# A change to a kernel

A Trainium2 kernel in Tile for eight cores. Each change is traced through the code before it is run; then its result is given, and at the end why.

## The inputs

From the reference program:

~~~python
kernel_name = 'mk_seq_postln_d1_jaxref_r8_444841'
~~~

The reference program's inputs, by name, type and shape, before any split over the cores:

~~~text
L0_attn_x: bfloat16 [4, 1024, 128]
L0_attn_log_A_diag: bfloat16 [128, 16]
L0_attn_B_w: bfloat16 [16, 128]
L0_attn_C_w: bfloat16 [128, 16]
L0_attn_D_vec: bfloat16 [128]
L0_ffn_ln1_w: bfloat16 [128]
L0_ffn_ln1_b: bfloat16 [128]
L0_ffn_ln2_w: bfloat16 [128]
L0_ffn_ln2_b: bfloat16 [128]
L0_ffn_conv_w: bfloat16 [128, 1, 3]
L0_ffn_attn_w: bfloat16 [128, 384]
L0_ffn_proj_w: bfloat16 [128, 128]
L0_ffn_router_w: bfloat16 [128, 4]
L0_ffn_expert_wv: bfloat16 [4, 128, 1024]
L0_ffn_expert_proj: bfloat16 [4, 512, 128]
~~~

## The kernel

This version passes the check below. Parts that the changes do not touch are left out, as marked.

~~~python
import numpy as np
import concourse.bass as bass
import concourse.tile as tile
from concourse import mybir
F32 = mybir.dt.float32
BF = mybir.dt.bfloat16
ALU = mybir.AluOpType
ACTF = mybir.ActivationFunctionType
AX = mybir.AxisListType
EPS = 1e-5
FULL = 31.9
SHIFT = (14.0 * float(np.sqrt(8.0)), -34.0 * float(np.sqrt(8.0)))
S8 = float(1.0 / np.sqrt(8.0))
def input_shard_spec():
    return {"L0_attn_x": (("core_a", "core_b"), None, None)}
def _tables():
    p = np.arange(128)
    ident = np.eye(128, dtype=np.float32)
    l = np.arange(8)
    j = p // 16
    negpow = np.where(l[None] >= j[:, None], -(l[None] - j[:, None]), -1e30).astype(np.float32)
    wscale = -(7 - j)[:, None].astype(np.float32)
# ... lines 23 to 27 left out
    inv = np.concatenate([inv, inv])
    def rope(t):
        fr = t[..., None] * inv
        return [np.cos(fr).reshape(128, -1), np.sin(fr).reshape(128, -1)]
# ... lines 32 to 35 left out
    for par in (0, 1):
# ... lines 37 to 40 left out
def body(tc, ins, outs, dbg=None):
    nc = tc.nc
    cst_np, dyn_np = _tables()
    V, A, G, T, S = nc.vector, nc.scalar, nc.gpsimd, nc.tensor, nc.sync
# ... lines 45 to 47 left out
    par = pid % 2
    with (
        tc.tile_pool(name="cst", bufs=1) as cp,
        tc.tile_pool(name="work", bufs=2) as wp,
        tc.tile_pool(name="pt", bufs=6) as ppool,
        tc.tile_pool(name="big", bufs=2, space=bass.MemoryType.PSUM) as bigp,
        tc.tile_pool(name="acc", bufs=1, space=bass.MemoryType.PSUM) as accp,
        tc.tile_pool(name="mid", bufs=3, space=bass.MemoryType.PSUM) as midp,
    ):
        def sb(name, shape, dt=F32):
            return cp.tile(shape, dt, name=name)
        def big(name):
            return bigp.tile([128, 1024], F32, name=name, tag="big")
        def mid(name, dt=F32):
            return midp.tile([128, 512 if dt == F32 else 1024], dt, name=name, tag="mid")
# ... lines 63 to 102 left out
        def take(n):
            r = cst[:, o[0]:o[0] + n]
            o[0] += n
            return r
        negpow, wscale, d16, negl, d8 = take(8), take(1), take(16), take(8), take(8)
        ident_t = sb("ident", [128, 128])
        ident = ident_t[:]
        G.memset(ident, 0.0)
        G.affine_select(out=ident, in_=ident, compare_op=ALU.not_equal, fill=1.0, base=0, pattern=[[-1, 128]], channel_multiplier=1)
        identb = sb("identb", [128, 128], BF)
# ... lines 113 to 120 left out
        hT = sb("hT", [128, 1026])
        V.memset(hT[:, 0:2], 0.0)
        Vst = sb("Vst", [128, 8, 16, 32], BF)
        V.memset(Vst[:, :, :, 16:32], 1.0)
        V.tensor_copy(out=identb[:], in_=ident)
        epsc = sb("epsc", [128, 2])
        G.memset(epsc[:, 0:1], -0.5)
        heat = accp.tile([128, 512], F32, name="heat", tag="O")
        def warmup(n, w=512):
            for _ in range(n):
                T.matmul(heat[:, 0:w], warm[:, 0:128], warm[:, 0:w], start=True, stop=True)
        warmup(5)
        rep = sb("rep", [128, 2, 8, 16], BF)
        V.tensor_copy(out=rep[:, 0], in_=lA[:].unsqueeze(1).to_broadcast([128, 8, 16]))
        G.tensor_copy(out=rep[:, 1], in_=Cw[:].unsqueeze(1).to_broadcast([128, 8, 16]))
        XT = sb("XT", [128, 8, 128], BF)
        ec_ps = mid("ec_ps", BF)
        xTv = [big("xT%d" % h)[:, 0:512].bitcast(BF) for h in range(2)]
        def xt_half(h):
            for l in range(4):
                T.transpose(xTv[h][:, l * 128:(l + 1) * 128], xt[:, (4 * h + l) * 128:(4 * h + l + 1) * 128], identb[:])
            V.tensor_copy(out=XT[:, 4 * h:4 * h + 4].rearrange("p a b -> p (a b)"), in_=xTv[h][:, 0:512])
# ... lines 143 to 149 left out
        ET = sb("ET", [128, 128])
# ... lines 151 to 153 left out
        W = sb("W", [128, 128, 16])
        def make_w(q):
            V.tensor_tensor(out=W[:, 32 * q:32 * q + 32], in0=Gf[:, 32 * q:32 * q + 32].unsqueeze(2).to_broadcast([128, 32, 16]),
                            in1=d16.unsqueeze(1).to_broadcast([128, 32, 16]), op=ALU.mult)
        V.tensor_copy(out=Zb[:, 112:128], in_=pt_ps[:, 0:16])
        make_w(0)
        P32 = sb("P32", [128, 32])
        A.copy(out=P32[:], in_=pt_ps[:, 16:48])
# ... lines 162 to 171 left out
        def make_dec(q):
            A.copy(out=dec[:, 4 * q:4 * q + 4, 1:128], in_=A8[:, 4 * q:4 * q + 4].unsqueeze(2).to_broadcast([128, 4, 127]))
        A.copy(out=Bz[:, 1:129], in_=bt_ps[:, 0:128])
# ... lines 175 to 182 left out
        A.copy(out=P3[:], in_=pt_ps[:, 64:67])
        lw1, lb1 = P3[:, 1:2], P3[:, 2:3]
        CT = sb("CT", [128, 128])
        A.copy(out=CT[:], in_=ec_ps[:, 128:256])
        a2 = sb("a2", [128, 16, 8])
        G.tensor_tensor(out=a2[:], in0=E2[:].unsqueeze(2).to_broadcast([128, 16, 8]),
                        in1=negl.unsqueeze(1).to_broadcast([128, 16, 8]), op=ALU.mult)
        D1 = sb("D1", [128, 1])
        G.tensor_scalar(out=D1[:], in0=P3[:, 0:1], scalar1=1.0, scalar2=None, op0=ALU.add)
        dgf = sb("dgf", [128, 128])
        G.tensor_scalar(out=dgf[:], in0=ident, scalar1=D1[:], scalar2=None, op0=ALU.mult)
        dg = sb("dg", [128, 2, 128], BF)
        G.tensor_copy(out=dg[:, 0], in_=dgf[:])
        G.tensor_sub(out=dg[:, 1], in0=dgf[:], in1=dg[:, 0])
        A.activation(a2[:], a2[:], ACTF.Exp)
        G.tensor_tensor(out=a2[:], in0=a2[:], in1=C2.unsqueeze(2).to_broadcast([128, 16, 8]), op=ALU.mult)
        CA = sb("CA", [128, 16, 8, 8])
        def make_ca(h):
            G.tensor_tensor(out=CA[:, 8 * h:8 * h + 8].rearrange("p g l d -> p (g l) d"),
                            in0=a2[:, 8 * h:8 * h + 8].rearrange("p g l -> p (g l)").unsqueeze(2).to_broadcast([128, 64, 8]),
                            in1=d8.unsqueeze(1).to_broadcast([128, 64, 8]), op=ALU.mult)
        M = sb("M", [128, 8, 128])
        def make_m(l0):
            for l in range(l0, l0 + 4):
                A.activation(M[:, l], ET[:], ACTF.Exp, scale=negpow[:, l:l + 1])
            G.tensor_tensor(out=M[:, l0:l0 + 4], in0=M[:, l0:l0 + 4], in1=CT[:].unsqueeze(1).to_broadcast([128, 4, 128]), op=ALU.mult)
# ... lines 209 to 215 left out
        hc = sb("hc", [128, 1024])
        hcb = sb("hcb", [128, 2, 1024], BF)
        hcq = sb("hcq", [128, 4, 2, 128], BF)
        wkv = sb("wkv", [128, 384], BF)
        wq = sb("wq", [128, 256], BF)
        wq4 = wqkv[:].rearrange("d (k h t f) -> d k h t f", k=3, h=16, t=2)
        G.tensor_copy(out=wkv[:, 0:128], in_=wqkv[:, 128:256])
        G.tensor_copy(out=wkv[:, 256:384], in_=wqkv[:, 256:384])
        G.tensor_copy(out=wq[:, 0:128], in_=wqkv[:, 0:128])
        for k, dst in ((0, wq[:, 128:256]), (1, wkv[:, 128:256])):
# ... lines 226 to 228 left out
        Kst = sb("Kst", [128, 4, 1024], BF)
        Qst = sb("Qst", [128, 4, 512], BF)
        XKs = []
        for i in range(2):
            XK = sb("XK%d" % i, [128, 3, 16, 32], BF)
# ... lines 234 to 241 left out
        convf = sb("convf", [128, 3])
        G.tensor_copy(out=convf[:], in_=convw[:])
        maskb = sb("maskb", [128, 128], BF)
        G.tensor_copy(out=maskb[:].rearrange("p (t u) -> p t u", t=2), in_=dyn[:, 0:64].unsqueeze(1).to_broadcast([128, 2, 64]))
        cosk, sink = dyn[:, 128:192], dyn[:, 192:256]
        bd16, cfew = dyn[:, 256:272], dyn[:, 272:273]
        GM = sb("GM", [128, 144], BF)
        ck4 = cosk.rearrange("p (t d) -> p t d", d=8)
        sk4 = sink.rearrange("p (t d) -> p t d", d=8)
        cq4 = dyn[:, 64:96].rearrange("p (a d) -> p a d", d=8)
        sq4 = dyn[:, 96:128].rearrange("p (a d) -> p a d", d=8)
        projf = sb("projf", [128, 128])
        G.tensor_copy(out=projf[:], in_=projw[:])
        rtf = sb("rtf", [128, 4])
        G.tensor_copy(out=rtf[:], in_=rtw[:])
        ln2f = sb("ln2f", [128, 256])
        G.tensor_copy(out=ln2f[:], in_=ln2wb[:])
        PD = []
# ... lines 260 to 264 left out
        H = sb("H", [128, 16, 128])
# ... lines 266 to 268 left out
        U = []
        def ustep(q):
            U.append(mid("U%d" % q))
            for k in range(4):
                g = 4 * q + k
                T.matmul(U[q][:, k * 128:(k + 1) * 128], W[:, g * 8:(g + 1) * 8, :].rearrange("p a b -> p (a b)"), Bs, start=True, stop=True)
            V.tensor_tensor_scan(out=H[:, 4 * q:4 * q + 4].rearrange("p a b -> p (a b)"),
                                 data0=dec[:, 4 * q:4 * q + 4].rearrange("p a b -> p (a b)"),
                                 data1=U[q][:], initial=0.0, op0=ALU.mult, op1=ALU.add)
        def hca(q):
            for g in range(4 * q, 4 * q + 4):
                T.matmul(yb[g // 8][:, g % 8 * 64:g % 8 * 64 + 64], H[:, g], CA[:, g].rearrange("p l d -> p (l d)"), start=False, stop=False, skip_group_check=True)
        def skip(b):
            for l in range(8):
                for h in range(2):
                    T.matmul(yv[b][:, :, l, :], XT[:, l], dg[:, h, 64 * b:64 * b + 64], start=(l == 0 and h == 0), stop=False, skip_group_check=True)
        def inchunk(b):
            for l0 in (0, 4):
                T.matmul(yv[b][:, :, l0:l0 + 4, :], Bt, M4[:, 8 * b:8 * b + 8, l0:l0 + 4, :], start=False, stop=(l0 == 4), skip_group_check=True)
# ... lines 288 to 308 left out
        A.copy(out=ysb[:, 0:8].rearrange("p g l d -> p (g l d)"), in_=yb[0][:, 0:512])
        for l in range(8):
            V.bn_stats(out=st[:, l, 1], in_=yv[1][:, :, l, :])
        A.copy(out=ysb[:, 8:16].rearrange("p g l d -> p (g l d)"), in_=yb[1][:, 0:512])
        for l in range(8):
            V.bn_aggr(out=mv[:, l], in_=st[:, l])
        var = sb("var", [128, 2, 8])
        V.tensor_scalar(out=var[:, 0], in0=mv[:, :, 1], scalar1=1.0 + EPS, scalar2=EPS * EPS, op0=ALU.mult, op1=ALU.add)
        V.tensor_scalar(out=var[:, 1], in0=mv[:, :, 1], scalar1=EPS, scalar2=None, op0=ALU.add)
        r = sb("r", [128, 2, 8])
        A.activation(r[:], var[:], ACTF.Sqrt)
        V.reciprocal(out=r[:], in_=r[:])
        mr = sb("mr", [128, 2, 8])
        V.scalar_tensor_tensor(out=mr[:], in0=r[:], scalar=-1.0, in1=mv[:, :, 0].unsqueeze(1).to_broadcast([128, 2, 8]), op0=ALU.mult, op1=ALU.mult)
        h1 = sb("h1", [128, 8, 128])
        ysl = lambda l: ysb[:, :, l, :]
        hd8 = lambda ap: ap.rearrange("p (g d) -> p g d", d=8)
        for l in range(8):
            if l in (1, 4, 6):
                A.activation(hd8(h1[:, l]), ysl(l), ACTF.Identity, scale=r[:, 0, l:l + 1], bias=mr[:, 0, l:l + 1])
            else:
                V.tensor_scalar(out=hd8(h1[:, l]), in0=ysl(l), scalar1=mv[:, l, 0:1], scalar2=r[:, 0, l:l + 1], op0=ALU.subtract, op1=ALU.mult)
        A.activation(tab[:, 1:2], tab[:, 0:1], ACTF.Exp)
        tp = [mid("tp%d" % h) for h in range(2)]
        for l in range(8):
            T.transpose(tp[l // 4][:, l % 4 * 128:l % 4 * 128 + 128], h1[:, l], ident)
        warmup(9)
        hTv = hT[:, 2:1026].rearrange("d (c l) -> d l c", l=8)
        def evac(a):
            c = slice(32 * a, 32 * a + 32)
            for h in range(2):
                dst, src = hTv[:, 4 * h:4 * h + 4, c], tp[h][:].rearrange("d (l c) -> d l c", l=4)[:, :, c]
                if a == 0:
                    V.tensor_scalar(out=dst, in0=src, scalar1=lw1, scalar2=lb1, op0=ALU.mult, op1=ALU.add)
                else:
                    A.activation(dst, src, ACTF.Identity, scale=lw1, bias=lb1)
        for a in range(4):
            evac(a)
        x1 = sb("x1", [128, 8, 128])
        x1q = sb("x1q", [128, 4, 128])
        x1p = x1[:].rearrange("c (l p) d -> c l p d", p=2)
        def residual(ls):
            for l in ls:
                A.activation(hd8(x1[:, l]), ysl(l), ACTF.Identity, scale=r[:, 1, l:l + 1], bias=mr[:, 1, l:l + 1])
        def residual_out():
            for a in range(4):
                S.dma_start(out=x1q[:, a, :], in_=x1p[32 * a:32 * a + 32, :, bass.ds(par, 1), :])
        free = [3]
        def need(k):
            while free[0] < k:
                yield
            free[0] -= k
        def prep(a):
            s0, s1 = a * 256, a * 256 + 256
            fast = a == 0
            nm = "_%d" % a
            def wt(name, shape, dt=F32):
                return wp.tile(shape, dt, name=name + nm, tag=name)
            if fast:
                V.tensor_scalar(out=hc[:, s0:s1], in0=hT[:, s0:s1], scalar1=convf[:, 0:1], scalar2=None, op0=ALU.mult)
                for t in (1, 2):
                    V.scalar_tensor_tensor(out=hc[:, s0:s1], in0=hT[:, s0 + t:s1 + t], scalar=convf[:, t:t + 1], in1=hc[:, s0:s1], op0=ALU.mult, op1=ALU.add)
                V.tensor_copy(out=hcb[:, 0, s0:s1], in_=hc[:, s0:s1])
                V.tensor_sub(out=hcb[:, 1, s0:s1], in0=hc[:, s0:s1], in1=hcb[:, 0, s0:s1])
            else:
                A.activation(hc[:, s0:s1], hT[:, s0:s1], ACTF.Copy, scale=convf[:, 0:1])
                yield
                for t in (1, 2):
                    V.scalar_tensor_tensor(out=hc[:, s0:s1], in0=hT[:, s0 + t:s1 + t], scalar=convf[:, t:t + 1], in1=hc[:, s0:s1], op0=ALU.mult, op1=ALU.add)
                yield
                A.copy(out=hcb[:, 0, s0:s1], in_=hc[:, s0:s1])
                G.tensor_sub(out=hcb[:, 1, s0:s1], in0=hc[:, s0:s1], in1=hcb[:, 0, s0:s1])
                yield
                yield
            V.tensor_copy(out=hcq[:, a], in_=hcb[:, :, s0:s1].rearrange("d e (r p) -> d e r p", p=2)[:, :, :, bass.ds(par, 1)])
            yield from need(2)
            KQ = [mid("KQ%d_%d" % (a, t)) for t in range(2)]
            for t in range(2):
                for e in range(2):
                    T.matmul(KQ[t][:, 0:384], hcb[:, e, s0 + t * 128:s0 + t * 128 + 128], wkv[:], start=(e == 0), stop=(e == 1))
                for e in range(2):
                    T.matmul(KQ[t][:, 384:512], hcq[:, a, e], wq[:, t * 128:t * 128 + 128], start=(e == 0), stop=(e == 1), skip_group_check=True)
            yield
            XK = XKs[a % 2]
            t1 = wt("t1", [128, 2, 16, 8])
            t2 = wt("t2", [128, 2, 16, 8])
            kf = wt("kf", [128, 3, 16, 8])
            u1 = wt("u1", [128, 16, 8])
            u2 = wt("u2", [128, 16, 8])
            n2 = wt("n2", [128, 16])
            hd = lambda ap: ap.rearrange("p (h d) -> p h d", d=8)
            bc = lambda ap: ap.unsqueeze(1).to_broadcast([128, 16, 8])
            vv = [hd(KQ[b][:, 256:384]) for b in range(2)]
            def from_dve(b):
                V.tensor_tensor(out=t1[:, b], in0=hd(KQ[b][:, 0:128]), in1=bc(ck4[:, 2 * a + b]), op=ALU.mult)
                V.tensor_tensor(out=t2[:, b], in0=hd(KQ[b][:, 128:256]), in1=bc(sk4[:, 2 * a + b]), op=ALU.mult)
                V.tensor_tensor(out=(u1, u2)[b][:], in0=hd(KQ[b][:, 384:512]), in1=bc((cq4, sq4)[b][:, a]), op=ALU.mult)
            def from_act(b):
                A.copy(out=Vst[:, 2 * a + b, :, 0:8], in_=vv[b])
            if fast:
                residual(range(0, 4))
            from_dve(0)
            from_act(1)
            from_dve(1)
            from_act(0)
            (V if fast else G).tensor_add(out=kf[:, 0:2], in0=t1[:], in1=t2[:])
            G.tensor_add(out=kf[:, 2], in0=u1[:], in1=u2[:])
            kf2 = kf[:, 0:2].rearrange("p b h d -> p (b h) d")
            XK2 = XK[:, 0:2].rearrange("p b h r -> p (b h) r")
            if not fast:
                for b in range(2):
                    V.tensor_sub(out=Vst[:, 2 * a + b, :, 8:16], in0=vv[b], in1=Vst[:, 2 * a + b, :, 0:8])
                free[0] += 2
                yield
            A.copy(out=XK2[:, :, 0:24].rearrange("p x (s d) -> p x s d", d=8)[:, :, 0:3:2], in_=kf2.unsqueeze(2).to_broadcast([128, 32, 2, 8]))
            qdst, qsrc = XK[:, 2, :, 0:16].rearrange("p h (s d) -> p h s d", d=8), kf[:, 2].unsqueeze(2).to_broadcast([128, 16, 2, 8])
            if fast:
                G.tensor_copy(out=qdst, in_=qsrc)
            else:
                A.copy(out=qdst, in_=qsrc)
            if not fast:
                yield
            (V if fast else G).tensor_sub(out=XK2[:, :, 8:16], in0=kf2, in1=XK2[:, :, 0:8])
            G.tensor_sub(out=XK[:, 2, :, 16:24], in0=kf[:, 2], in1=XK[:, 2, :, 0:8])
            yield from need(1)
            kp = mid("kp%d" % a)
            if fast:
                kb = sb("kb", [128, 2, 128], BF)
                V.tensor_copy(out=kb[:], in_=kf[:, 0:2].rearrange("p b h d -> p b (h d)"))
                warmup(3)
                for b in range(2):
                    T.matmul(kp[:, 0:128], kb[:, b], kb[:, b], start=(b == 0), stop=(b == 1))
                for b in range(2):
                    T.matmul(kp[:, 128:129], kb[:, b], XK[:, b, 0, 24:25], start=(b == 0), stop=(b == 1))
            qT_ps = kp[:, 288:416]
            T.transpose(qT_ps, kf[:, 2].rearrange("p h d -> p (h d)"), ident)
            if not fast:
                yield
            if a == 2:
                G.memset(XK[:, 2, :, 25], SHIFT[1])
            qT = wt("qT", [128, 128], BF)
            if fast:
                V.tensor_tensor(out=hd(GM[:, 0:128]), in0=hd(kp[:, 0:128]), in1=bd16.unsqueeze(2).to_broadcast([128, 16, 8]), op=ALU.mult)
                V.tensor_scalar(out=GM[:, 128:144], in0=bd16, scalar1=kp[:, 128:129], scalar2=None, op0=ALU.mult)
                A.copy(out=qT[:], in_=qT_ps)
                residual(range(4, 8))
                residual_out()
            else:
                V.tensor_copy(out=qT[:], in_=qT_ps)
                yield
            T.matmul(kp[:, 144:288], qT[:], GM[:], start=True, stop=True)
            if not fast:
                yield
            mu = kp[:, 272:288]
            pr_ = wt("pr", [128, 16, 8])
            V.tensor_tensor(out=pr_[:], in0=hd(kp[:, 144:272]), in1=kf[:, 2], op=ALU.mult)
            mu2 = wt("mu2", [128, 16])
            A.activation(mu2[:], mu, ACTF.Square)
            V.tensor_reduce(out=n2[:], in_=pr_[:], axis=AX.X, op=ALU.add)
            V.tensor_sub(out=n2[:], in0=n2[:], in1=mu2[:])
            V.tensor_scalar(out=n2[:], in0=n2[:], scalar1=0.0, scalar2=None, op0=ALU.max)
            shi = wt("shi", [128, 16], mybir.dt.int32)
            V.tensor_scalar(out=shi[:], in0=n2[:].bitcast(mybir.dt.int32), scalar1=0.5, scalar2=float(0x1FBD1DF5), op0=ALU.mult, op1=ALU.add)
            V.scalar_tensor_tensor(out=XK[:, 2, :, 24], in0=shi[:].bitcast(F32), scalar=cfew if fast else -2.8, in1=mu, op0=ALU.mult, op1=ALU.subtract)
            free[0] += 1
            yield
            if not fast:
                yield
            if fast:
                warmup(1)
            yield from need(1)
            kt = mid("kt%d" % a, BF)
            for m in range(4):
                for b in range(2):
                    T.transpose(kt[:, m * 256 + b * 128:m * 256 + b * 128 + 128], XK[:, b, 4 * m:4 * m + 4, :].rearrange("p h r -> p (h r)"), identb[:])
            if not fast:
                yield
                V.tensor_copy(out=Kst[:, :, s0:s1], in_=kt[:].rearrange("p (m k) -> p m k", m=4))
                free[0] += 1
                yield from need(1)
                qt = mid("qt%d" % a, BF)[:, 0:512]
            else:
                qt = big("qt%d" % a)[:, 0:256].bitcast(BF)
            for m in range(4):
                T.transpose(qt[:, m * 128:m * 128 + 128], XK[:, 2, 4 * m:4 * m + 4, :].rearrange("p h r -> p (h r)"), identb[:])
            if not fast:
                yield
                V.tensor_copy(out=Qst[:, :, a * 128:a * 128 + 128], in_=qt.rearrange("p (m k) -> p m k", m=4))
                free[0] += 1
            else:
                for mh in (0, 2):
                    V.tensor_copy(out=Kst[:, mh:mh + 2, s0:s1], in_=kt[:, 256 * mh:256 * mh + 512].rearrange("p (m k) -> p m k", m=2))
                    V.tensor_copy(out=Qst[:, mh:mh + 2, a * 128:a * 128 + 128], in_=qt[:, 128 * mh:128 * mh + 256].rearrange("p (m k) -> p m k", m=2))
                for b in range(2):
                    V.tensor_sub(out=Vst[:, 2 * a + b, :, 8:16], in0=vv[b], in1=Vst[:, 2 * a + b, :, 0:8])
                free[0] += 3
# ... lines 505 to 508 left out
        oks = sb("oks", [1, 1])
        unsafe = sb("unsafe", [1, 1], mybir.dt.int32)
        def check_sums():
            rf = rls[:].rearrange("p a h -> p (a h)")
            G.tensor_scalar(out=okf[:], in0=rf, scalar1=1e-30, scalar2=None, op0=ALU.is_ge)
            G.tensor_scalar(out=okb[:], in0=rf, scalar1=1e30, scalar2=None, op0=ALU.is_le)
            G.tensor_tensor(out=okb[:], in0=okb[:], in1=okf[:], op=ALU.mult)
            cnt = accp.tile([128, 512], F32, name="cnt", tag="O")
            T.matmul(cnt[0:1, 0:64], ones[:, 0:1], okb[:], start=True, stop=True)
            V.tensor_reduce(out=oks[:], in_=cnt[0:1, 0:64], axis=AX.X, op=ALU.add)
            V.tensor_scalar(out=unsafe[:], in0=oks[:], scalar1=FULL, scalar2=None, op0=ALU.is_lt)
        def true_max(a):
            n = 256 * (a + 1)
            mx = wp.tile([128, 16], F32, name="tm%d" % a, tag="tm")
# ... lines 523 to 537 left out
        def true_max_masks():
            V.memset(Xm[:], 0.0)
            V.memset(mq[:, 0], 3e38)
            V.memset(mq[:, 1], -3e38)
            mt = mid("mt", BF)
            T.transpose(mt[:, 0:128], maskb[:], identb[:])
            for i in range(2):
                rows_ = slice(64 * i, 64 * i + 64)
                V.tensor_scalar(out=mq[rows_, i], in0=mt[rows_, 0:128], scalar1=1.5e38, scalar2=2.0, op0=ALU.subtract, op1=ALU.mult)
        def rstd(dst, var):
            V.tensor_scalar(out=dst, in0=var, scalar1=EPS, scalar2=None, op0=ALU.add)
            G.tensor_tensor(out=dst, in0=dst, in1=epsc[:, 0:1], op=ALU.pow)
        def layer_stats(src, nm):
            s6 = wp.tile([128, 6], F32, name="s6" + nm, tag="s6")
            m2 = wp.tile([128, 2], F32, name="m2" + nm, tag="m2")
            rs = wp.tile([128, 1], F32, name="rs" + nm, tag="rs")
            V.bn_stats(out=s6[:], in_=src)
            V.bn_aggr(out=m2[:], in_=s6[:])
            rstd(rs[:], m2[:, 1:2])
            return m2[:, 0:1], rs[:]
        nrot = [0, 0]
        accs, left, got = {}, {}, {}
        def pv(st):
            a, P, banks = st["a"], st["P"], st["banks"]
            fresh = a not in accs
            if fresh:
                accs[a] = accp.tile([128, 512], F32, name="O%d" % a, tag="O")
                left[a] = 16 * (2 * a + 2)
            O = accs[a]
# ... lines 567 to 575 left out
        def qk(st):
            a, banks = st["a"], st["banks"]
            sp = st["sp"] = big("s%d_%s" % (a, "_".join(str(t) for t in banks[0])))
            for z, (_, kind, _) in enumerate(banks[0]):
                for (off, i, qlo) in ([(64, 2 * a + 1, 64), (128, 2 * a, 0)] if kind == "d" else [(0, kind, 0)]):
                    for b in range(2):
                        h, _, col = banks[b][z]
                        m, g = h // 4, h % 4
                        c0 = b * 512 + col + off
                        T.matmul(sp[:, c0:c0 + 128 - qlo], Kst[32 * g:32 * g + 32, m, i * 128:(i + 1) * 128],
                                 Qst[32 * g:32 * g + 32, m, a * 128 + qlo:a * 128 + 128], start=True, stop=True)
        fold = lambda ap: ap.rearrange("p b (h c) -> p (b h) c", h=2)
        def expo(st):
# ... lines 589 to 595 left out
            if nd == 0:
                P = ppool.tile([128, 2, 512], BF, name="P%d_%s" % (a, "_".join(str(t) for t in banks[0])), tag="P")
                A.activation(P[:, :, 0:n], sp3[:, :, 0:n], ACTF.Exp, scale=S8)
            else:
                r = nd % 2
                P = PD[3 * r + nrot[r] % 3]
# ... lines 602 to 607 left out
        def diag(v, nd):
            if nd == 2:
                ap = fold(v)[:, :, 64:192]
            else:
                ap = v[:, :, 64:192]
            V.tensor_tensor(out=ap, in0=ap, in1=maskb[:].unsqueeze(1).to_broadcast([128, 2 * nd, 128]), op=ALU.min)
        def msk(st):
            if st["nd"]:
                diag(st["P"][:], st["nd"])
        pipe = []
        def phase(new):
            pipe.append(new)
            for fn, st in zip((qk, expo, msk, pv), pipe[::-1]):
                if st is not None:
                    fn(st)
            del pipe[:-3]
# ... lines 624 to 643 left out
        def attn(a):
            for banks in steps(a):
                step(a, banks)
        def norm(a, O):
            O3 = O[:].rearrange("p (h e) -> p h e", e=32)
            rl = rls[:, a]
            V.reciprocal(out=rl, in_=O3[:, :, 16])
            ys = wp.tile([128, 16, 8], F32, name="ys%d" % a, tag="ys")
            V.tensor_reduce(out=ys[:], in_=O3[:, :, 0:16].rearrange("p h (t d) -> p h d t", t=2), axis=AX.X, op=ALU.add)
            V.tensor_tensor(out=ys[:], in0=ys[:], in1=rl.unsqueeze(2).to_broadcast([128, 16, 8]), op=ALU.mult)
            if dbg: dbg("ys%d" % a, ys[:].rearrange("p h d -> p (h d)"))
            return ys
        def tail(a):
# ... lines 657 to 660 left out
            E = V if last else G
            def wt(name, shape, dt=F32):
                return wp.tile(shape, dt, name="%s_%d" % (name, a), tag=name)
# ... lines 664 to 732 left out
            yield
            yield from need(1)
            po = mid("po%d" % a)
            for ft in range(4):
                T.matmul(po[:], ac[:, ft], ep[:, ft].rearrange("p e c -> p (e c)"), start=(ft == 0), stop=(ft == 3))
            yield
            for e in range(4):
                V.scalar_tensor_tensor(out=xs[:], in0=po[:, e * 128:(e + 1) * 128], scalar=mk[:, e:e + 1], in1=xs[:], op0=ALU.mult, op1=ALU.add)
            free[0] += 1
            mu, rs = layer_stats(xs[:], "b%d" % a)
            yield
            yield
            V.tensor_scalar(out=ob[:, a], in0=xs[:], scalar1=mu, scalar2=rs, op0=ALU.subtract, op1=ALU.mult)
        def advance(gens, times=1):
            for _ in range(times):
                for g in list(gens):
                    if next(g, "end") == "end":
                        gens.remove(g)
        if True:
            pr = [prep(a) for a in range(4)]
            tl = [tail(a) for a in range(4)]
            first = [pr[0]]
            advance(first, 2)
            advance([pr[1]], 2)
            first = [pr[0]]
            while first:
                advance(first)
                advance([pr[1]])
            sched.__exit__(None, None, None)
            plan = [[pr[1], pr[2]], [pr[2], tl[0], pr[3]], [pr[3], tl[0], tl[1]], [tl[0], tl[1], tl[2]]]
            gone = set()
            def work(gens):
                for g in list(gens):
                    if g in gone or next(g, "end") == "end":
                        gone.add(g)
                        gens.remove(g)
            for a in range(4):
                while a and pr[a] not in gone:
                    work([pr[a]])
                bg = list(plan[a])
                for banks in steps(a):
# ... lines 774 to 804 left out
def kernel(tc, ins, outs):
    body(tc, ins, outs)
~~~

## The check

Each version is built for the chip and then run in the instruction-level simulator with its race detector on. The run must end, and the outputs must be finite and agree with the reference within bounds. A version can fail by a data race, a semaphore race, a deadlock, NaN or inf, wrong values, a read of memory that it has not written, or a refusal by the build. The simulator fills memory that was never written with NaN and refuses most reads of bytes that still belong to an earlier tile. Tile gives a tile its slot at its first write; tiles of one tag take their slots in the order in which the code first writes them, while other ready work may be reordered; a deadlock over slots is found when the kernel is built. The race detector takes semaphore waits and drains, with what follows from them, as order. Queue order serves between TensorE's matmuls and transposes, except in the row-tile case below; on another engine it does not order a compute instruction's write after an earlier compute instruction's read, whatever the distance. It also counts as data races, when nothing orders them, two engines on one PSUM bank and 32-partition quadrant, reads included; two matmuls from different row tiles of one tiling mode into one bank and quadrant; and two Pool instructions in which different Q7 cores both read or both write the same 16 partitions, the cores being counted from each operand's start partition. A wait on an engine's compute instruction covers its earlier compute instructions. Most reads of SBUF or PSUM bytes last written under another tensor's name are refused, padding included.

## Change 1, to the kernel above

~~~diff
--- before.py
+++ after.py
@@ -329,27 +329,24 @@
             else:
                 V.tensor_scalar(out=hd8(h1[:, l]), in0=ysl(l), scalar1=mv[:, l, 0:1], scalar2=r[:, 0, l:l + 1], op0=ALU.subtract, op1=ALU.mult)
         A.activation(tab[:, 1:2], tab[:, 0:1], ACTF.Exp)
-        tp = [mid("tp%d" % h) for h in range(2)]
+        tp = [big("tp%d" % h) for h in range(2)]
         for l in range(8):
             T.transpose(tp[l // 4][:, l % 4 * 128:l % 4 * 128 + 128], h1[:, l], ident)
         warmup(9)
         hTv = hT[:, 2:1026].rearrange("d (c l) -> d l c", l=8)
-        def evac(a):
+        def evac(a, h, eng):
             c = slice(32 * a, 32 * a + 32)
-            for h in range(2):
-                dst, src = hTv[:, 4 * h:4 * h + 4, c], tp[h][:].rearrange("d (l c) -> d l c", l=4)[:, :, c]
-                if a == 0:
-                    V.tensor_scalar(out=dst, in0=src, scalar1=lw1, scalar2=lb1, op0=ALU.mult, op1=ALU.add)
-                else:
-                    A.activation(dst, src, ACTF.Identity, scale=lw1, bias=lb1)
-        for a in range(4):
-            evac(a)
+            dst, src = hTv[:, 4 * h:4 * h + 4, c], tp[h][:, 0:512].rearrange("d (l c) -> d l c", l=4)[:, :, c]
+            if eng is V:
+                V.tensor_scalar(out=dst, in0=src, scalar1=lw1, scalar2=lb1, op0=ALU.mult, op1=ALU.add)
+            else:
+                A.activation(dst, src, ACTF.Identity, scale=lw1, bias=lb1)
         x1 = sb("x1", [128, 8, 128])
         x1q = sb("x1q", [128, 4, 128])
         x1p = x1[:].rearrange("c (l p) d -> c l p d", p=2)
         def residual(ls):
             for l in ls:
-                A.activation(hd8(x1[:, l]), ysl(l), ACTF.Identity, scale=r[:, 1, l:l + 1], bias=mr[:, 1, l:l + 1])
+                G.tensor_scalar(out=hd8(x1[:, l]), in0=ysl(l), scalar1=r[:, 1, l:l + 1], scalar2=mr[:, 1, l:l + 1], op0=ALU.mult, op1=ALU.add)
         def residual_out():
             for a in range(4):
                 S.dma_start(out=x1q[:, a, :], in_=x1p[32 * a:32 * a + 32, :, bass.ds(par, 1), :])
@@ -358,150 +355,239 @@
             while free[0] < k:
                 yield
             free[0] -= k
-        def prep(a):
-            s0, s1 = a * 256, a * 256 + 256
-            fast = a == 0
-            nm = "_%d" % a
-            def wt(name, shape, dt=F32):
-                return wp.tile(shape, dt, name=name + nm, tag=name)
-            if fast:
+        hd = lambda ap: ap.rearrange("p (h d) -> p h d", d=8)
+        bc = lambda ap: ap.unsqueeze(1).to_broadcast([128, 16, 8])
+        class Prep:
+            def __init__(self, a):
+                self.a, self.s0, self.s1 = a, a * 256, a * 256 + 256
+                self.XK = XKs[a % 2]
+                self.XK2 = self.XK[:, 0:2].rearrange("p b h r -> p (b h) r")
+                self.t1 = self.wt("t1", [128, 2, 16, 8])
+                self.t2 = self.wt("t2", [128, 2, 16, 8])
+                self.kf = self.wt("kf", [128, 3, 16, 8])
+                self.u = [self.wt("u1", [128, 16, 8]), self.wt("u2", [128, 16, 8])]
+                self.n2 = self.wt("n2", [128, 16])
+            def wt(self, name, shape, dt=F32):
+                return wp.tile(shape, dt, name="%s_%d" % (name, self.a), tag=name)
+            def conv_dve(self):
+                s0, s1 = self.s0, self.s1
                 V.tensor_scalar(out=hc[:, s0:s1], in0=hT[:, s0:s1], scalar1=convf[:, 0:1], scalar2=None, op0=ALU.mult)
                 for t in (1, 2):
                     V.scalar_tensor_tensor(out=hc[:, s0:s1], in0=hT[:, s0 + t:s1 + t], scalar=convf[:, t:t + 1], in1=hc[:, s0:s1], op0=ALU.mult, op1=ALU.add)
-                V.tensor_copy(out=hcb[:, 0, s0:s1], in_=hc[:, s0:s1])
-                V.tensor_sub(out=hcb[:, 1, s0:s1], in0=hc[:, s0:s1], in1=hcb[:, 0, s0:s1])
-            else:
-                A.activation(hc[:, s0:s1], hT[:, s0:s1], ACTF.Copy, scale=convf[:, 0:1])
-                yield
-                for t in (1, 2):
-                    V.scalar_tensor_tensor(out=hc[:, s0:s1], in0=hT[:, s0 + t:s1 + t], scalar=convf[:, t:t + 1], in1=hc[:, s0:s1], op0=ALU.mult, op1=ALU.add)
-                yield
-                A.copy(out=hcb[:, 0, s0:s1], in_=hc[:, s0:s1])
-                G.tensor_sub(out=hcb[:, 1, s0:s1], in0=hc[:, s0:s1], in1=hcb[:, 0, s0:s1])
-                yield
-                yield
-            V.tensor_copy(out=hcq[:, a], in_=hcb[:, :, s0:s1].rearrange("d e (r p) -> d e r p", p=2)[:, :, :, bass.ds(par, 1)])
+            def taps_act(self):
+                s0, s1 = self.s0, self.s1
+                self.tp = [hc[:, s0:s1], self.wt("tap1", [128, 256])[:], self.wt("tap2", [128, 256])[:]]
+                for t in range(3):
+                    A.activation(self.tp[t], hT[:, s0 + t:s1 + t], ACTF.Copy, scale=convf[:, t:t + 1])
+            def taps_pool(self):
+                s0, s1 = self.s0, self.s1
+                self.tp = [hc[:, s0:s1], self.wt("tap1", [128, 256])[:], self.wt("tap2", [128, 256])[:]]
+                for t in range(3):
+                    G.tensor_tensor(out=self.tp[t], in0=hT[:, s0 + t:s1 + t], in1=convf[:, t:t + 1].to_broadcast([128, 256]), op=ALU.mult)
+            def taps_sum(self):
+                G.tensor_add(out=self.tp[0], in0=self.tp[0], in1=self.tp[1])
+                G.tensor_add(out=self.tp[0], in0=self.tp[0], in1=self.tp[2])
+            def hi(self, copy):
+                copy(out=hcb[:, 0, self.s0:self.s1], in_=hc[:, self.s0:self.s1])
+            def lo(self, eng):
+                eng.tensor_sub(out=hcb[:, 1, self.s0:self.s1], in0=hc[:, self.s0:self.s1], in1=hcb[:, 0, self.s0:self.s1])
+            def own(self):
+                V.tensor_copy(out=hcq[:, self.a], in_=hcb[:, :, self.s0:self.s1].rearrange("d e (r p) -> d e r p", p=2)[:, :, :, bass.ds(par, 1)])
+            def project(self, KQ):
+                self.KQ = KQ
+                self.vv = [hd(KQ[b][:, 256:384]) for b in range(2)]
+                for t in range(2):
+                    for e in range(2):
+                        T.matmul(KQ[t][:, 0:384], hcb[:, e, self.s0 + t * 128:self.s0 + t * 128 + 128], wkv[:], start=(e == 0), stop=(e == 1))
+                    for e in range(2):
+                        T.matmul(KQ[t][:, 384:512], hcq[:, self.a, e], wq[:, t * 128:t * 128 + 128], start=(e == 0), stop=(e == 1), skip_group_check=True)
+            def rope(self, b):
+                a, KQ = self.a, self.KQ
+                V.tensor_tensor(out=self.t1[:, b], in0=hd(KQ[b][:, 0:128]), in1=bc(ck4[:, 2 * a + b]), op=ALU.mult)
+                V.tensor_tensor(out=self.t2[:, b], in0=hd(KQ[b][:, 128:256]), in1=bc(sk4[:, 2 * a + b]), op=ALU.mult)
+                V.tensor_tensor(out=self.u[b][:], in0=hd(KQ[b][:, 384:512]), in1=bc((cq4, sq4)[b][:, a]), op=ALU.mult)
+            def v_hi(self):
+                for b in range(2):
+                    A.copy(out=Vst[:, 2 * self.a + b, :, 0:8], in_=self.vv[b])
+            def v_lo(self):
+                for b in range(2):
+                    V.tensor_sub(out=Vst[:, 2 * self.a + b, :, 8:16], in0=self.vv[b], in1=Vst[:, 2 * self.a + b, :, 0:8])
+            def k_sum(self, eng):
+                eng.tensor_add(out=self.kf[:, 0:2], in0=self.t1[:], in1=self.t2[:])
+            def q_sum(self):
+                G.tensor_add(out=self.kf[:, 2], in0=self.u[0][:], in1=self.u[1][:])
+            def k_hi(self, copy):
+                copy(out=self.XK2[:, :, 0:24].rearrange("p x (s d) -> p x s d", d=8)[:, :, 0:3:2],
+                     in_=self.kf[:, 0:2].rearrange("p b h d -> p (b h) d").unsqueeze(2).to_broadcast([128, 32, 2, 8]))
+            def k_lo(self, eng):
+                eng.tensor_sub(out=self.XK2[:, :, 8:16], in0=self.kf[:, 0:2].rearrange("p b h d -> p (b h) d"), in1=self.XK2[:, :, 0:8])
+            def q_hi(self):
+                G.tensor_copy(out=self.XK[:, 2, :, 0:16].rearrange("p h (s d) -> p h s d", d=8), in_=self.kf[:, 2].unsqueeze(2).to_broadcast([128, 16, 2, 8]))
+            def q_lo(self):
+                G.tensor_sub(out=self.XK[:, 2, :, 16:24], in0=self.kf[:, 2], in1=self.XK[:, 2, :, 0:8])
+            def q_turn(self, kp):
+                self.kp = kp
+                T.transpose(kp[:, 288:416], self.kf[:, 2].rearrange("p h d -> p (h d)"), ident)
+                self.qT = self.wt("qT", [128, 128], BF)
+            def q_turned(self, copy):
+                copy(out=self.qT[:], in_=self.kp[:, 288:416])
+            def moments(self):
+                T.matmul(self.kp[:, 144:288], self.qT[:], GM[:], start=True, stop=True)
+            def mean2(self):
+                self.mu = self.kp[:, 272:288]
+                self.mu2 = self.wt("mu2", [128, 16])
+                A.activation(self.mu2[:], self.mu, ACTF.Square)
+            def power(self):
+                pr_ = self.wt("pr", [128, 16, 8])
+                V.tensor_tensor(out=pr_[:], in0=hd(self.kp[:, 144:272]), in1=self.kf[:, 2], op=ALU.mult)
+                V.tensor_reduce(out=self.n2[:], in_=pr_[:], axis=AX.X, op=ALU.add)
+            def shift(self):
+                V.tensor_sub(out=self.n2[:], in0=self.n2[:], in1=self.mu2[:])
+                V.tensor_scalar(out=self.n2[:], in0=self.n2[:], scalar1=0.0, scalar2=None, op0=ALU.max)
+                shi = self.wt("shi", [128, 16], mybir.dt.int32)
+                V.tensor_scalar(out=shi[:], in0=self.n2[:].bitcast(mybir.dt.int32), scalar1=0.5, scalar2=float(0x1FBD1DF5), op0=ALU.mult, op1=ALU.add)
+                V.scalar_tensor_tensor(out=self.XK[:, 2, :, 24], in0=shi[:].bitcast(F32), scalar=cfew if self.a == 0 else -2.8, in1=self.mu, op0=ALU.mult, op1=ALU.subtract)
+            def k_turn(self, kt):
+                self.kt = kt
+                for m in range(4):
+                    for b in range(2):
+                        T.transpose(kt[:, m * 256 + b * 128:m * 256 + b * 128 + 128], self.XK[:, b, 4 * m:4 * m + 4, :].rearrange("p h r -> p (h r)"), identb[:])
+            def k_stack(self, mh, copy):
+                copy(out=Kst[:, mh:mh + 2, self.s0:self.s1], in_=self.kt[:, 256 * mh:256 * mh + 512].rearrange("p (m k) -> p m k", m=2))
+            def q_stack_turn(self, qt):
+                self.qt = qt
+                for m in range(4):
+                    T.transpose(qt[:, m * 128:m * 128 + 128], self.XK[:, 2, 4 * m:4 * m + 4, :].rearrange("p h r -> p (h r)"), identb[:])
+            def q_stack(self, mh, copy, n=2):
+                copy(out=Qst[:, mh:mh + n, self.a * 128:self.a * 128 + 128], in_=self.qt[:, 128 * mh:128 * mh + 128 * n].rearrange("p (m k) -> p m k", m=n))
+        def gram(p, kp):
+            kb = sb("kb", [128, 2, 128], BF)
+            V.tensor_copy(out=kb[:], in_=p.kf[:, 0:2].rearrange("p b h d -> p b (h d)"))
+            warmup(2)
+            for b in range(2):
+                T.matmul(kp[:, 0:128], kb[:, b], kb[:, b], start=(b == 0), stop=(b == 1))
+            for b in range(2):
+                T.matmul(kp[:, 128:129], kb[:, b], p.XK[:, b, 0, 24:25], start=(b == 0), stop=(b == 1))
+        def gram_mask(kp):
+            V.tensor_tensor(out=hd(GM[:, 0:128]), in0=hd(kp[:, 0:128]), in1=bd16.unsqueeze(2).to_broadcast([128, 16, 8]), op=ALU.mult)
+            V.tensor_scalar(out=GM[:, 128:144], in0=bd16, scalar1=kp[:, 128:129], scalar2=None, op0=ALU.mult)
+        def prep_first():
+            p, q = Prep(0), Prep(1)
+            evac(0, 1, A)
+            evac(0, 0, V)
+            p.conv_dve()
+            p.hi(V.tensor_copy)
+            p.lo(V)
+            p.own()
+            evac(1, 0, A)
+            evac(1, 1, A)
+            q.taps_act()
+            residual(range(0, 6))
+            q.taps_sum()
+            p.project([mid("KQ0_0"), mid("KQ0_1")])
+            q.hi(A.copy)
+            q.lo(G)
+            p.v_hi()
+            p.rope(0)
+            p.rope(1)
+            p.k_sum(V)
+            p.q_sum()
+            kp = mid("kp0")
+            gram(p, kp)
+            p.k_hi(A.copy)
+            p.q_hi()
+            p.q_turn(kp)
+            p.q_turned(A.copy)
+            p.q_lo()
+            for a in (2, 3):
+                for h in range(2):
+                    evac(a, h, A)
+            p.k_lo(V)
+            q.own()
+            gram_mask(kp)
+            p.k_turn(big("kt0")[:, 0:512].bitcast(BF))
+            p.moments()
+            kq1 = big("KQ1")
+            q.project([kq1[:, 0:512], kq1[:, 512:1024]])
+            p.mean2()
+            p.power()
+            p.v_lo()
+            p.k_stack(0, A.copy)
+            p.k_stack(2, A.copy)
+            q.v_hi()
+            p.shift()
+            p.q_stack_turn(mid("qt0", BF))
+            residual(range(6, 8))
+            residual_out()
+            q.rope(0)
+            p.q_stack(0, V.tensor_copy)
+            p.q_stack(2, V.tensor_copy)
+            q.rope(1)
+            q.v_lo()
+            q.k_sum(G)
+            q.q_sum()
+            return q
+        def prep_second(q):
+            q.k_hi(A.copy)
+            q.q_hi()
+            yield from need(1)
+            q.q_turn(mid("kp1"))
+            q.k_lo(G)
+            q.q_lo()
+            q.q_turned(V.tensor_copy)
+            yield
+            q.moments()
+            yield from finish(q)
+        def finish(p):
+            p.mean2()
+            p.power()
+            p.shift()
+            free[0] += 1
+            yield
+            yield from need(1)
+            p.k_turn(mid("kt%d" % p.a, BF))
+            yield
+            p.k_stack(0, V.tensor_copy)
+            p.k_stack(2, V.tensor_copy)
+            free[0] += 1
+            yield from need(1)
+            p.q_stack_turn(mid("qt%d" % p.a, BF))
+            yield
+            p.q_stack(0, V.tensor_copy, 4)
+            free[0] += 1
+        def prep(a):
+            p = Prep(a)
+            if a == 2:
+                G.memset(p.XK[:, 2, :, 25], SHIFT[1])
+            p.taps_pool()
+            p.taps_sum()
+            yield
+            p.hi(G.tensor_copy)
+            p.lo(G)
+            yield
+            p.own()
             yield from need(2)
-            KQ = [mid("KQ%d_%d" % (a, t)) for t in range(2)]
-            for t in range(2):
-                for e in range(2):
-                    T.matmul(KQ[t][:, 0:384], hcb[:, e, s0 + t * 128:s0 + t * 128 + 128], wkv[:], start=(e == 0), stop=(e == 1))
-                for e in range(2):
-                    T.matmul(KQ[t][:, 384:512], hcq[:, a, e], wq[:, t * 128:t * 128 + 128], start=(e == 0), stop=(e == 1), skip_group_check=True)
-            yield
-            XK = XKs[a % 2]
-            t1 = wt("t1", [128, 2, 16, 8])
-            t2 = wt("t2", [128, 2, 16, 8])
-            kf = wt("kf", [128, 3, 16, 8])
-            u1 = wt("u1", [128, 16, 8])
-            u2 = wt("u2", [128, 16, 8])
-            n2 = wt("n2", [128, 16])
-            hd = lambda ap: ap.rearrange("p (h d) -> p h d", d=8)
-            bc = lambda ap: ap.unsqueeze(1).to_broadcast([128, 16, 8])
-            vv = [hd(KQ[b][:, 256:384]) for b in range(2)]
-            def from_dve(b):
-                V.tensor_tensor(out=t1[:, b], in0=hd(KQ[b][:, 0:128]), in1=bc(ck4[:, 2 * a + b]), op=ALU.mult)
-                V.tensor_tensor(out=t2[:, b], in0=hd(KQ[b][:, 128:256]), in1=bc(sk4[:, 2 * a + b]), op=ALU.mult)
-                V.tensor_tensor(out=(u1, u2)[b][:], in0=hd(KQ[b][:, 384:512]), in1=bc((cq4, sq4)[b][:, a]), op=ALU.mult)
-            def from_act(b):
-                A.copy(out=Vst[:, 2 * a + b, :, 0:8], in_=vv[b])
-            if fast:
-                residual(range(0, 4))
-            from_dve(0)
-            from_act(1)
-            from_dve(1)
-            from_act(0)
-            (V if fast else G).tensor_add(out=kf[:, 0:2], in0=t1[:], in1=t2[:])
-            G.tensor_add(out=kf[:, 2], in0=u1[:], in1=u2[:])
-            kf2 = kf[:, 0:2].rearrange("p b h d -> p (b h) d")
-            XK2 = XK[:, 0:2].rearrange("p b h r -> p (b h) r")
-            if not fast:
-                for b in range(2):
-                    V.tensor_sub(out=Vst[:, 2 * a + b, :, 8:16], in0=vv[b], in1=Vst[:, 2 * a + b, :, 0:8])
-                free[0] += 2
-                yield
-            A.copy(out=XK2[:, :, 0:24].rearrange("p x (s d) -> p x s d", d=8)[:, :, 0:3:2], in_=kf2.unsqueeze(2).to_broadcast([128, 32, 2, 8]))
-            qdst, qsrc = XK[:, 2, :, 0:16].rearrange("p h (s d) -> p h s d", d=8), kf[:, 2].unsqueeze(2).to_broadcast([128, 16, 2, 8])
-            if fast:
-                G.tensor_copy(out=qdst, in_=qsrc)
-            else:
-                A.copy(out=qdst, in_=qsrc)
-            if not fast:
-                yield
-            (V if fast else G).tensor_sub(out=XK2[:, :, 8:16], in0=kf2, in1=XK2[:, :, 0:8])
-            G.tensor_sub(out=XK[:, 2, :, 16:24], in0=kf[:, 2], in1=XK[:, 2, :, 0:8])
+            p.project([mid("KQ%d_%d" % (a, t)) for t in range(2)])
+            yield
+            p.rope(0)
+            p.rope(1)
+            p.v_hi()
+            p.v_lo()
+            free[0] += 2
+            p.k_sum(G)
+            p.q_sum()
+            yield
+            p.q_hi()
+            p.k_hi(G.tensor_copy)
             yield from need(1)
-            kp = mid("kp%d" % a)
-            if fast:
-                kb = sb("kb", [128, 2, 128], BF)
-                V.tensor_copy(out=kb[:], in_=kf[:, 0:2].rearrange("p b h d -> p b (h d)"))
-                warmup(3)
-                for b in range(2):
-                    T.matmul(kp[:, 0:128], kb[:, b], kb[:, b], start=(b == 0), stop=(b == 1))
-                for b in range(2):
-                    T.matmul(kp[:, 128:129], kb[:, b], XK[:, b, 0, 24:25], start=(b == 0), stop=(b == 1))
-            qT_ps = kp[:, 288:416]
-            T.transpose(qT_ps, kf[:, 2].rearrange("p h d -> p (h d)"), ident)
-            if not fast:
-                yield
-            if a == 2:
-                G.memset(XK[:, 2, :, 25], SHIFT[1])
-            qT = wt("qT", [128, 128], BF)
-            if fast:
-                V.tensor_tensor(out=hd(GM[:, 0:128]), in0=hd(kp[:, 0:128]), in1=bd16.unsqueeze(2).to_broadcast([128, 16, 8]), op=ALU.mult)
-                V.tensor_scalar(out=GM[:, 128:144], in0=bd16, scalar1=kp[:, 128:129], scalar2=None, op0=ALU.mult)
-                A.copy(out=qT[:], in_=qT_ps)
-                residual(range(4, 8))
-                residual_out()
-            else:
-                V.tensor_copy(out=qT[:], in_=qT_ps)
-                yield
-            T.matmul(kp[:, 144:288], qT[:], GM[:], start=True, stop=True)
-            if not fast:
-                yield
-            mu = kp[:, 272:288]
-            pr_ = wt("pr", [128, 16, 8])
-            V.tensor_tensor(out=pr_[:], in0=hd(kp[:, 144:272]), in1=kf[:, 2], op=ALU.mult)
-            mu2 = wt("mu2", [128, 16])
-            A.activation(mu2[:], mu, ACTF.Square)
-            V.tensor_reduce(out=n2[:], in_=pr_[:], axis=AX.X, op=ALU.add)
-            V.tensor_sub(out=n2[:], in0=n2[:], in1=mu2[:])
-            V.tensor_scalar(out=n2[:], in0=n2[:], scalar1=0.0, scalar2=None, op0=ALU.max)
-            shi = wt("shi", [128, 16], mybir.dt.int32)
-            V.tensor_scalar(out=shi[:], in0=n2[:].bitcast(mybir.dt.int32), scalar1=0.5, scalar2=float(0x1FBD1DF5), op0=ALU.mult, op1=ALU.add)
-            V.scalar_tensor_tensor(out=XK[:, 2, :, 24], in0=shi[:].bitcast(F32), scalar=cfew if fast else -2.8, in1=mu, op0=ALU.mult, op1=ALU.subtract)
-            free[0] += 1
-            yield
-            if not fast:
-                yield
-            if fast:
-                warmup(1)
-            yield from need(1)
-            kt = mid("kt%d" % a, BF)
-            for m in range(4):
-                for b in range(2):
-                    T.transpose(kt[:, m * 256 + b * 128:m * 256 + b * 128 + 128], XK[:, b, 4 * m:4 * m + 4, :].rearrange("p h r -> p (h r)"), identb[:])
-            if not fast:
-                yield
-                V.tensor_copy(out=Kst[:, :, s0:s1], in_=kt[:].rearrange("p (m k) -> p m k", m=4))
-                free[0] += 1
-                yield from need(1)
-                qt = mid("qt%d" % a, BF)[:, 0:512]
-            else:
-                qt = big("qt%d" % a)[:, 0:256].bitcast(BF)
-            for m in range(4):
-                T.transpose(qt[:, m * 128:m * 128 + 128], XK[:, 2, 4 * m:4 * m + 4, :].rearrange("p h r -> p (h r)"), identb[:])
-            if not fast:
-                yield
-                V.tensor_copy(out=Qst[:, :, a * 128:a * 128 + 128], in_=qt.rearrange("p (m k) -> p m k", m=4))
-                free[0] += 1
-            else:
-                for mh in (0, 2):
-                    V.tensor_copy(out=Kst[:, mh:mh + 2, s0:s1], in_=kt[:, 256 * mh:256 * mh + 512].rearrange("p (m k) -> p m k", m=2))
-                    V.tensor_copy(out=Qst[:, mh:mh + 2, a * 128:a * 128 + 128], in_=qt[:, 128 * mh:128 * mh + 256].rearrange("p (m k) -> p m k", m=2))
-                for b in range(2):
-                    V.tensor_sub(out=Vst[:, 2 * a + b, :, 8:16], in0=vv[b], in1=Vst[:, 2 * a + b, :, 0:8])
-                free[0] += 3
+            p.q_turn(mid("kp%d" % a))
+            p.q_turned(V.tensor_copy)
+            p.q_lo()
+            p.k_lo(G)
+            yield
+            p.moments()
+            yield
+            yield from finish(p)
         ob = sb("ob", [128, 4, 128], BF)
         rls = sb("rls", [128, 4, 16])
         okf = sb("okf", [128, 64])
@@ -749,15 +835,8 @@
                     if next(g, "end") == "end":
                         gens.remove(g)
         if True:
-            pr = [prep(a) for a in range(4)]
+            pr = [None, prep_second(prep_first()), prep(2), prep(3)]
             tl = [tail(a) for a in range(4)]
-            first = [pr[0]]
-            advance(first, 2)
-            advance([pr[1]], 2)
-            first = [pr[0]]
-            while first:
-                advance(first)
-                advance([pr[1]])
             sched.__exit__(None, None, None)
             plan = [[pr[1], pr[2]], [pr[2], tl[0], pr[3]], [pr[3], tl[0], tl[1]], [tl[0], tl[1], tl[2]]]
             gone = set()
~~~

### Trace

1. Hunks in order.
 - `tp` moves from tag "mid" (3 slots, one bank each) to tag "big" (2 slots, two banks each).
 - `evac` now takes `(a, h, eng)`, and its loop over `a` is removed.
 - `residual` moves from ScalarE to Pool and touches `ysb`, `r`, `mr`, `x1`.
 - `prep` becomes class `Prep` plus `gram`, `gram_mask`, `prep_first`, `prep_second`, `finish` and a shorter `prep`.
 - New work tags are `tap1` and `tap2`. `kt0` and `KQ1` use "big"; `qt0` uses "mid".
 - The `pr` list starts with None, and the `advance` loop is removed.

2. PSUM space. "big" holds 2 x 4 KiB = 4 banks, "acc" 1 and "mid" 3, which makes 8. No pool changed size. SBUF grows by tap1 and tap2: 2 tags x 2 slots x 256 x 4 B = 4 KiB per partition. The total cannot be formed because allocation lines are left out; the growth is small.

3. Can `tp` in "big" wait for ever? `yb` is allocated in left-out lines, so its tag is not printed. Its printed readers (`bn_stats`, the two `A.copy` into `ysb`) all precede the `T.transpose(tp...)`, which needs `h1`, which needs `ysb` and the statistics. Any slot held by `yb` is therefore released by work that does not need `tp`.

4. The next "big" tiles. `kt0` is first written by `p.k_turn(big("kt0")...)`, `KQ1` by `q.project`. The evac calls are (0,1), (0,0), (1,0), (1,1), then `for a in (2, 3)` with both h: eight pairs, the full set, all ahead of `k_turn`. Both `tp` slots thus get released without needing `kt0` or `KQ1`. `KQ1` is read by `q.v_hi`, `q.rope(0)`, `q.rope(1)` and `q.v_lo`, all inside `prep_first`; `kt0` by two `k_stack` calls there. The score tiles `s0_...` come later. No cycle.

5. The "mid" tag in `prep_first`. The order is KQ0_0, KQ0_1, kp0, qt0. The fourth needs KQ0_0's slot; its readers `p.v_hi`, `p.rope(0)` and `p.v_lo` precede `p.q_stack_turn(mid("qt0", BF))`. Does qt0's transpose depend on something that needs its own slot? It needs `p.shift`, hence kp0, `GM` and `qT`, all already placed. Closed.

6. The counter `free`. It starts at 3, and `prep_first` does not touch it. Its mid tiles have all their readers emitted before return, so 3 is accurate. `prep_second`: need 1, `finish` +1, need 1 +1, need 1 +1. `prep`: need 2, +2 after `v_lo`, need 1, then `finish`. Each balances. Could `while a and pr[a] not in gone` spin? At a = 1, pr[1] holds at most 1 and pr[2] at most 2; when pr[1] lacks its one tile it holds none itself, so at least 1 remains. At a = 2 the tail's claims are partly left out; the print does not show a spin, and the shorter generator has fewer trips.

7. Shapes. `kt0` is `[:, 0:512].bitcast(BF)`, 1024 bf16 in 2 KiB, one bank. `k_turn` ends at 3*256+128+128 = 1024. `k_stack(2)` reads 512:1024. `qt0` ends at 512; `q_stack(2)` reads 256:512. `KQ1` halves 0:512 and 512:1024 each fill one bank, so no matmul crosses a bank. Within a bank the 384:512 group starts after the 0:384 group has finished. The Trainium skill says a starting matmul clears bits and not data, so the finished part survives.

8. Halo of the convolution. `hT` column = token + 2. For a = 0 columns 0:258 are read: the two zeroed columns and tokens 0..255. evac(0,·) covers c 0..31, eight l each, tokens 0..255. For a = 1 columns 256:514 need tokens 254..511; evac(1,·) precedes `q.taps_act`. For a = 3 columns 768:1026 end at token 1023; evac(3,·) was emitted in `prep_first`. All are written.

9. Operand legality on Pool. The Trainium skill says Pool cannot touch PSUM. `residual` reads `ysb`, `r`, `mr`: `r` and `mr` are `sb`. `ysb` is evacuated from `yb` by `A.copy`; its allocation is left out. `taps_pool` reads `hT` and `convf`; `k_hi(G.tensor_copy)`, `k_lo(G)` and `q_lo` use `kf` and `XK`; `hi` and `lo` use `hc` and `hcb`. All SBUF. `v_lo`, `rope`, `power` and `shift` read PSUM and stay on VectorE, with one PSUM tensor each.

10. Same-bank concurrency. evac(0,1) on ScalarE reads tp1 while evac(0,0) on VectorE reads tp0: separate slots, separate banks. evac(1,0) then reads tp0 on ScalarE beside VectorE's reader. Tile orders two engines on the same bank of one tensor. The same holds for `v_hi` against `rope` on KQ1, and `mean2` against `power` on kp0.

11. Does the early `G.memset(p.XK[:, 2, :, 25], SHIFT[1])` spoil query block 0, which shares XKs[0]? `prep(2)` is a generator and runs only on its first `next`, after `prep_first` returned. `p.q_stack_turn` of block 0 was traced earlier, so the memset is a tracked write after that read. Block 2's query transpose follows. Closed.

12. Is `gram` moved before `k_hi` reading unwritten XK? It reads only `p.XK[:, b, 0, 24:25]`; `k_hi` writes 0:24 and `k_lo` 8:16, so column 24 never came from them; its writer lies in the left-out setup. `GM` is written by `gram_mask` before `p.moments`, and `q.moments` comes later.

13. Work tags with two slots. `kf_2` needs `kf_0` free: last read in `p.power`, already emitted. `kf_3` needs `kf_1`; pr[3] joins at a = 1, after pr[1] is forced to finish. `tap1_3` needs `tap1_1`, whose last reader is `q.taps_sum`. `mu2` is written in `mean2` before `shift` reads it. No stale read.

14. Values. The taps are products then sums in the same order as before. `residual` computes scale*y + bias with the same operands and covers l 0..5 and 6..7 before `residual_out`. `shift` keeps `cfew` for a = 0 and -2.8 otherwise. XK parts 0:8, 8:16 and 16:24 get the same hi, lo, hi (K) and hi, hi, lo (Q).

15. Names. `hd` and `bc` are now in `body`. `pr[0]` is None, but the printed plan uses pr[1..3] and the loop guards with `while a`.

16. No fault follows from the printed lines. The riskiest new access is `KQ1` in the "big" slot of a `tp` tile, closed by the `evac(a, h, A)` loop for a in (2, 3) ahead of it. Remaining doubt lies in the left-out tail's share of the mid slots and the SBUF total. The forecast is a pass.

Verdict before the run: it passes the check (chance of passing: 82 in 100).

### Result

The version passed the check.

## Why change 1 passed

A near version deadlocked:

~~~text
concourse.bass_interp.DeadlockException: Deadlock detected!
Tile kt0_569 (needed by I-570, InstMatmult from kernel.py::454) is waiting for a slot of tag 'mid' of pool 'mid' (bufs=3); all of that tag's slots are held by KQ0_0_524, KQ0_1_525, kp0_546.
If the tiles on a line above must be live at the same time, raise bufs= for their tag or give some of them another tag.
Core 0, ins I-571, InstMatmult from kernel.py::454 deadlocked waiting for instruction I-570, InstMatmult from kernel.py::454 to start in instruction I-571
Core 0, ins I-572, InstMatmult from kernel.py::454 deadlocked waiting for instruction I-570, InstMatmult from kernel.py::454 to start in instruction I-572
[cut]
~~~

From that version to this one:

~~~diff
--- before.py
+++ after.py
@@ -506,7 +506,8 @@
             q.own()
             gram_mask(kp)
-            p.k_turn(mid("kt0", BF))
+            p.k_turn(big("kt0")[:, 0:512].bitcast(BF))
             p.moments()
-            q.project([t[:, 0:512] for t in (big("KQ1_0"), big("KQ1_1"))])
+            kq1 = big("KQ1")
+            q.project([kq1[:, 0:512], kq1[:, 512:1024]])
             p.mean2()
             p.power()
~~~

The easiest place to break was the slot order of the "mid" tag in `prep_first`. That tag has `bufs=3`, and `KQ0_0`, `KQ0_1` and `kp0` fill it.

In the near version `p.k_turn(mid("kt0", BF))` asked for a fourth slot. The message names exactly those three holders, and later TensorE instructions waiting on I-570. The uses still to come were `p.v_lo()` for KQ0 and `p.moments()` (a write), `p.mean2()`, `p.power()` and `p.shift()` for `kp0`, all emitted after `k_turn`. Likely chain: `p.power()` needs `p.moments()`, which stands behind `k_turn` on TensorE, and `p.v_lo()` stands behind `p.power()` on VectorE. The message, as far as printed, shows the holders and further instructions of the same source line 454, the transposes of `k_turn`, waiting on I-570; that `p.moments()` stands behind them, and the VectorE part, are read from the code.

Now `p.k_turn(big("kt0")[:, 0:512].bitcast(BF))` needs a `tp` slot, and all eight `evac` calls are emitted before it. `kq1 = big("KQ1")` puts both projections into the two banks of one tile, so `kt0` and `KQ1` fit the two "big" slots. The fourth "mid" tile is then `qt0`, requested after `p.v_lo()`, `p.rope(0)` and `p.v_hi()`, so a KQ0 slot comes free without it.

The rule that one of a tag's slots must be free before a further tile of it is written comes from the check's text and the message.

On a chip. No chip run of this version is shown, and a pass in the simulator leaves that open.

The trace in hindsight. The forecast was right. Steps 4 and 5 decided it: `tp` slots are released before `kt0` and `KQ1`, and KQ0's readers precede `qt0`. Step 16 names `KQ1` as riskiest; the near run shows `kt0`'s slot was the one that had failed, and step 4 covered it too.

Step 12 is false in "`k_hi` writes 0:24": the slice `[:, :, 0:3:2]` writes 0:8 and 16:24. Its conclusion about column 24 stands.

Steps 2, 3, 6, 9 and 12 rested in part on left-out lines: the SBUF total, the tag of `yb`, the tail's "mid" claims, the allocation of `ysb` and the writer of column 24. The pass settles these for the build and the simulator only.

To carry over. When tiles move between tags in a hand-ordered sequence, list each tag's first writes in order and check that, for every tile beyond `bufs`, the last accesses, reads and writes, of the tile it replaces are emitted earlier, or at least do not stand behind work that needs the new tile.
